# A change to a kernel

A Trainium2 kernel in raw Bass. Each change is traced through the code before it is run; then its result is given, and at the end why.

## The inputs

From the reference program:

~~~python
kernel_name = 'mk_prb_d1_jaxref_r4_b30741'
_drawn_inputs = setup_inputs
def setup_inputs(seed: int=0):
    np.random.seed(seed)
    _w = jnp.asarray
    def _L0_attn_setup():
        import jax, jax.numpy as jnp
        import numpy as np
        import math
        D_MODEL = 256
        NUM_HEADS = 16
        def alibi_slopes(num_heads):
            x = (2 ** 8) ** (1.0 / num_heads)
            return jnp.array([1.0 / x ** (i + 1) for i in range(num_heads)], dtype=jnp.float32)
        key = jax.random.key(seed)
        k1, k2 = jax.random.split(key)
        x = jax.random.normal(k1, (4, 512, D_MODEL), dtype=jnp.float32)
        W_kqv = jax.random.normal(k2, (3 * D_MODEL, D_MODEL), dtype=jnp.float32) * (1.0 / math.sqrt(D_MODEL))
        return {'x': x, 'W_kqv': W_kqv}
    _L0_attn_in = _L0_attn_setup()
    def _L0_ffn_setup():
        import jax, jax.numpy as jnp
        import numpy as np
        B, S, D = (1, 512, 256)
        E, K, F = (8, 2, 352)
        NS = 2
        SCALE = 2.5
        def _swiglu_mlp(x, wg, wu, wd):
            return jax.nn.silu(x @ wg) * (x @ wu) @ wd
        key = jax.random.key(seed)
        ks = jax.random.split(key, 8)
        s = 0.02
        return {'hidden_states': jax.random.normal(ks[0], (B, S, D), jnp.float32), 'gate_w': jax.random.normal(ks[1], (E, D), jnp.float32) * s, 'w_gate': jax.random.normal(ks[2], (E, D, F), jnp.float32) * s, 'w_up': jax.random.normal(ks[3], (E, D, F), jnp.float32) * s, 'w_down': jax.random.normal(ks[4], (E, F, D), jnp.float32) * s, 'sw_gate': jax.random.normal(ks[5], (D, F * NS), jnp.float32) * s, 'sw_up': jax.random.normal(ks[6], (D, F * NS), jnp.float32) * s, 'sw_down': jax.random.normal(ks[7], (F * NS, D), jnp.float32) * s}
    _L0_ffn_in = _L0_ffn_setup()
    _d = {'L0_attn_x': _L0_attn_in['x'], 'L0_attn_W_kqv': _L0_attn_in['W_kqv'], 'L0_ffn_gate_w': _L0_ffn_in['gate_w'], 'L0_ffn_w_gate': _L0_ffn_in['w_gate'], 'L0_ffn_w_up': _L0_ffn_in['w_up'], 'L0_ffn_w_down': _L0_ffn_in['w_down'], 'L0_ffn_sw_gate': _L0_ffn_in['sw_gate'], 'L0_ffn_sw_up': _L0_ffn_in['sw_up'], 'L0_ffn_sw_down': _L0_ffn_in['sw_down']}
    _x0 = _d['L0_attn_x']
    _d['L0_attn_x'] = jax.random.normal(jax.random.fold_in(jax.random.key(seed), 1), (8, 1024, 256), dtype=_x0.dtype)
    del _x0
    return _d
def setup_inputs(seed=0):
    import zlib
    import numpy as np
    out = dict(_drawn_inputs(seed))
    spreads = {}
    factors = {}
    for name, (base, spread) in spreads.items():
        noise = np.random.default_rng([zlib.crc32(name.encode()), seed]).standard_normal(out[name].shape)
        drawn = base * np.exp(spread * noise) if base else spread * noise
        out[name] = jnp.asarray(drawn.astype(out[name].dtype))
    for name, factor in factors.items():
        out[name] = (out[name] * factor).astype(out[name].dtype)
    return out
~~~

## The kernel

This version passes the check below. Parts that the changes do not touch are left out, as marked.

~~~python
from contextlib import ExitStack
import numpy as np
import concourse.bass as bass
from concourse import mybir
F32 = mybir.dt.float32
F32R = mybir.dt.float32r
I32 = mybir.dt.int32
ALU = mybir.AluOpType
ACT = mybir.ActivationFunctionType
AX = mybir.AxisListType
ds = bass.ds
P = 128
B, S, D = 8, 1024, 256
T = B * S
H, HD = 16, 16
E, F = 8, 352
NS = 2
EA = E + NS
KD = D // P
# ... lines 20 to 22 left out
TB = TT // P
# ... lines 24 to 29 left out
GROUPS = B * H // 4
GH = 4
HQ = S // 2
NK = S // P
VW = 32
S1_ROWS = 3 * HD + 2
S2_ROWS = 3 * HD + 3
def hold(eng, sem, value, passed):
    eng.wait_ge(sem, value).then_inc(passed, 1)
class Chain:
    def __init__(self, eng, sem, base=0, passed=None):
        self.eng, self.sem, self.base, self.passed, self.k = eng, sem, base, passed, 0
    def link(self, ins):
        ins.then_inc(self.sem, 1)
        self.k += 1
        if self.passed is None:
            self.eng.wait_ge(self.sem, self.base + self.k)
        else:
            hold(self.eng, self.sem, self.base + self.k, self.passed)
def steps(eng, n, unroll, emit, apart=1, lead=1):
    turns = (n - lead - apart) // unroll
# ... lines 51 to 57 left out
def build(nc, x, wqkv, gate_wt, w_gate, w_up, w_down, sw_gate, sw_up, sw_down, ident_in, tri_in, ali, out):
    with ExitStack() as kernel_ctx:
        def dram(name, shape, dt=F32):
            return nc.dram_tensor(name, shape, dt, kind="Internal").ap()
        scratch = dict(
# ... lines 63 to 68 left out
            base=dram("base_scratch", [T, D]),
            yr=dram("yr_scratch", [MOE_TILES * P, D]),
        )
        def sb(name, shape, dt=F32):
            return kernel_ctx.enter_context(nc.sbuf_tensor(name, shape, dt))
        keep = dict(
            ctx=kernel_ctx,
            ident=sb("ident", [P, P]),
# ... lines 77 to 82 left out
        with ExitStack() as early_ctx:
            def sb(name, shape, dt=F32):
                return early_ctx.enter_context(nc.sbuf_tensor(name, shape, dt))
            keep.update(
                staging=(sb("gu32", [P, KD, GU]), sb("dn32", [P, DN])),
                shared_gu=[sb(f"shared_gu_{h}", [P, KD * NS * GU], F32R) for h in ("hi", "lo")],
                shared_dn=[sb(f"shared_dn_{h}", [P, NS * DN], F32R) for h in ("hi", "lo")],
# ... lines 90 to 100 left out
def load_expert(eng, staging, g, u, d, landed):
    gu32, dn32 = staging
    eng.dma_start(gu32[:, :, 0:F], g.rearrange("(k p) f -> p k f", p=P)).then_inc(landed, 16)
    eng.dma_start(gu32[:, :, F:2 * F], u.rearrange("(k p) f -> p k f", p=P)).then_inc(landed, 16)
    eng.dma_start(dn32[:, 0:2 * D].rearrange("p (c d) -> p c d", c=2),
                  d[0:2 * P].rearrange("(c p) d -> p c d", p=P)).then_inc(landed, 16)
    eng.dma_start(dn32[0:FC[2], 2 * D:3 * D], d[2 * P:F]).then_inc(landed, 16)
def stage(nc, ctx, keep):
    def sb(name, shape, dt=F32):
        return ctx.enter_context(nc.sbuf_tensor(name, shape, dt))
    def ps(name, shape, dt=F32):
        return ctx.enter_context(nc.psum_tensor(name, shape, dt))
    def sem(name):
        return keep["ctx"].enter_context(nc.semaphore(name))
    return sb, ps, sem
def project(nc, keep, scratch, x, wqkv, gate_wt, sw_gate, sw_up, sw_down, ident_in, tri_in, ali):
    with ExitStack() as ctx:
        sb, ps, sem = stage(nc, ctx, keep)
        ident, logits, pick, slot, count, em8 = (keep[k] for k in ("ident", "logits", "pick", "slot", "count", "em8"))
# ... lines 120 to 128 left out
        ve, root, newt, half = sb("ve", [P, TB]), sb("root", [P, TB]), sb("newt", [P, TB]), sb("half", [P, TB])
# ... lines 130 to 144 left out
        block = ctx.enter_context(nc.Block())
        @block.sync
        def _(sp):
            sp.dma_start(w32[:, :, 0:3 * D], wqkv.rearrange("(k p) n -> p k n", p=P)).then_inc(s["w_in"], 16)
            sp.dma_start(w32[:, :, 3 * D:], gate_wt.rearrange("(k p) e -> p k e", p=P)).then_inc(s["w_in"], 16)
            sp.dma_start(ident[:], ident_in).then_inc(s["const_in"], 16)
            sp.dma_start(tri[:], tri_in).then_inc(s["const_in"], 16)
            sp.dma_start(scratch["ali"], ali).then_inc(s["ali_st"], 16)
            for i in range(2):
                sp.sem_inc(s[f"qk_st{i}"], 16)
                sp.sem_inc(s[f"v_st{i}"], 16)
            vr = scratch["v"].rearrange("(n b p) d -> n p b d", p=P, b=TB)
            def tile(n, u, turn, first, last):
                pick_n = (lambda a, m: a[m]) if isinstance(n, int) else (
                    lambda a, m: a[ds(m, 1)].rearrange("o p b d -> p (o b) d"))
                if first:
                    for i in range(NS):
                        cols = slice(i * F, (i + 1) * F)
# ... lines 163 to 177 left out
        def _(pool):
# ... lines 179 to 190 left out
            g.memset(half[:], -0.5).then_inc(s["iota_done"], 1)
# ... lines 192 to 197 left out
            g.iota(keep["token"][:], [[P, NBLK]], base=0, channel_multiplier=1).then_inc(s["iota_done"], 1)
# ... lines 199 to 202 left out
            def power(n):
                hold(pool, s["ve_ready"], n + 1, s["passed"])
                g.tensor_tensor(root[:], ve[:], half[:], ALU.pow).then_inc(s["pow_ready"], 1)
# ... lines 206 to 217 left out
            for i in range(NS):
                for src, hi, lo in parts[i]:
                    g.tensor_tensor(lo, src, hi.bitcast(F32), ALU.subtract).then_inc(s["split"], 1)
            pool.wait_ge(s["split"], 3 * NS)
        @block.vector
        def _(dve):
# ... lines 224 to 226 left out
            def moments(n, u, turn):
                c = Chain(dve, s["dve_ln"], n * LN_LINKS, s["passed"])
                dve.wait_ge(s[f"x_in{u}"], 16 * (turn + 1))
                for b in range(TB):
                    last = v.bn_stats(stats[:, b], x_sb[u][:, b])
                c.link(last)
                for b in range(TB):
                    last = v.bn_aggr(mv[:, b], stats[:, b])
# ... lines 235 to 237 left out
            def normalise(c, n, u, turn):
# ... lines 239 to 245 left out
                for b in range(TB):
                    last = v.tensor_scalar(xn[u][:, b], x_sb[u][:, b], mv[:, b, 0:1], newt[:, b:b + 1],
                                           ALU.subtract, ALU.mult)
                last.then_inc(s["xn_ready"], 1)
# ... lines 250 to 295 left out
            before = p_qk[0][:].rearrange("p (e n) -> p n e", e=E)
# ... lines 297 to 308 left out
        def _(act):
            a = nc.scalar
            def split_x(n, u):
                act.wait_ge(s["xt_ps"], n + 1)
                a.copy(xt_hi[u][:], p_xt[:]).then_inc(s["xt_hi_ok"], 1)
            split_x(0, 0)
            act.wait_ge(s["iota_done"], 7)
            def tile(n, u, turn, first, last):
# ... lines 317 to 324 left out
                for b in range(TB):
                    ins = a.copy(v_out[u][:, b, :, 0:HD], p_v[:, b, 0:D].rearrange("p (h c) -> p h c", h=H))
                ins.then_inc(s["v_ok"], 1)
                a.copy(logits[:, ds(n * TB * E, TB * E)].rearrange("p (b e) -> p b e", b=TB),
                       p_v[:, :, D:D + E]).then_inc(s["g_read"], 1)
                if isinstance(n, int) and n >= NT - NS - 1 and not last:
                    act.wait_ge(s["sw_in"], 64 * NS)
                    for src, hi, lo in parts[n - (NT - NS - 1)]:
                        a.copy(hi, src).then_inc(s["split_hi"], 1)
            steps(act, NT, 2, tile, apart=NS + 1)
        @block.tensor
        def _(pe):
            t = nc.tensor
            pe.wait_ge(s["const_in"], 32)
            def turn_x(n, u):
                pe.wait_ge(s["xn_ready"], n + 1)
                for b in range(TB):
                    for k in range(KD):
                        last = t.transpose(p_xt[:, k, b * P:(b + 1) * P], xn[u][:, b, k * P:(k + 1) * P], ident[:])
                last.then_inc(s["xt_ps"], 1)
            turn_x(0, 0)
            pe.wait_ge(s["dve_pro"], 2)
            def products(dst, lhs, rhs):
                n = 0
                for k in range(KD):
                    for a, b in ((0, 0), (0, 1), (1, 0)):
                        last = t.matmul(dst, lhs[a](k), rhs[b](k), start=(n == 0), stop=(n == 3 * KD - 1))
                        n += 1
                return last
            def tile(n, u, turn, first, last):
# ... lines 355 to 366 left out
                for b in range(TB):
                    ins = products(p_v[:, b, 0:D + E], xs(b), [lambda k, w=w: w[:, k, 2 * D:] for w in (w_hi, w_lo)])
                ins.then_inc(s["v_ps"], 1)
# ... lines 370 to 375 left out
def experts(nc, keep, scratch, x, w_gate, w_up, w_down):
    with ExitStack() as ctx:
        sb, ps, sem = stage(nc, ctx, keep)
        ident, count, em8 = keep["ident"], keep["count"], keep["em8"]
        wgu = [sb(f"wgu_{h}", [P, KD * E * GU], F32R) for h in ("hi", "lo")]
        wdn = [sb(f"wdn_{h}", [P, E * DN], F32R) for h in ("hi", "lo")]
# ... lines 382 to 385 left out
        xt = [[sb(f"xet_{h}{i}", [P, KD, P], F32R) for i in range(2)] for h in ("hi", "lo")]
        gated, h_sb = sb("gated", [P, F]), sb("h_sb", [P, F])
        ht = [[sb(f"ht_{h}{i}", [P, 3, P], F32R) for i in range(2)] for h in ("hi", "lo")]
# ... lines 389 to 394 left out
        base, end, one8 = sb("base", [P, E]), sb("end", [P, E]), sb("one8", [P, E])
# ... lines 396 to 403 left out
        block = ctx.enter_context(nc.Block())
# ... lines 405 to 409 left out
        def io(eng, q, n, src, dst, ids_of=None, residual=None):
            def load(j, u, free):
                if free is not None:
                    eng.wait_ge(q["xt_ps"], free)
                if ids_of is None:
                    eng.dma_start(x_sb[u][:], src[ds(j * P, P)]).then_inc(q[f"x_in{u}"], 16)
                else:
                    blk = eng.value_load(ids_of[0:1, ds(j, 1)], min_val=0, max_val=E * T // P - 1)
                    eng.dma_start(ids[u][:], src[ds(blk * P, P)]).then_inc(q[f"id_in{u}"], 16)
            for i in range(XB):
                eng.sem_inc(q[f"y_st{i}"], 16)
            for j in range(XB - 1):
                load(j, j, None)
            def load_residual(j, u, turn):
                eng.wait_ge(q[f"y_st{u}"], 16 * (turn + 1))
                eng.dma_start(y_sb[u][:], residual[ds(j * P, P)]).then_inc(q[f"r_in{u}"], 16)
# ... lines 426 to 438 left out
            def store(j, u):
                eng.wait_ge(q["y_free"], j + 2)
                eng.dma_start(dst[ds(j * P, P)], y_sb[u][:]).then_inc(q[f"y_st{u}"], 16)
            steps(eng, n, XB, step, apart=XB - 1)
            store(n - 1, (n - 1) % XB)
            for i in range(XB):
                eng.wait_ge(q[f"y_st{i}"], 16 * (n // XB + 1))
# ... lines 446 to 467 left out
        def _(pool):
# ... lines 469 to 482 left out
            for e in range(E):
# ... lines 484 to 486 left out
                for src, hi, lo in parts:
                    g.tensor_copy(hi, src).then_inc(s["split"], 1)
                pool.wait_ge(s["split"], 6 * e + 3)
                for src, hi, lo in parts:
                    g.tensor_tensor(lo, src, hi.bitcast(F32), ALU.subtract).then_inc(s["split"], 1)
# ... lines 492 to 499 left out
        def pe_stream(pe, q, n, subs, gu, dn, gu_off, dn_off):
            t = nc.tensor
            n_exp = NS if subs == NS else E
            def turn_x(j, u, turn):
                pe.wait_ge(q[f"x_in{u}"], 16 * (turn + 1))
                for k in range(KD):
                    last = t.transpose(p_x[:, k], x_sb[u][:, k * P:(k + 1) * P], ident[:])
                last.then_inc(q["xt_ps"], 1)
            def project_up(j, u, off, up):
                i = 0
                for k in range(KD):
                    for a, b in ((0, 0), (0, 1), (1, 0)):
                        ins = t.matmul((p_gate, p_up)[up][:, 0:F], xt[a][u % 2][:, k],
# ... lines 513 to 515 left out
                ins.then_inc(q["up_ps" if up else "gate_ps"], 1)
            def turn_h(job):
                pe.wait_ge(q["h_ok"], job + 1)
                for c, rows in enumerate(FC):
                    ins = t.transpose(p_h[0:rows, c], h_sb[:, c * P:c * P + rows], ident[:])
                ins.then_inc(q["ht_ps"], 1)
            def down(j, sub, par, off):
# ... lines 523 to 526 left out
                for c, rows in enumerate(FC):
                    for a, b in ((0, 0), (0, 1), (1, 0)):
                        last = t.matmul(p_y[:, 0:D], ht[a][par][0:rows, c], dn[b][0:rows, ds(off + c * D, D)],
                                        start=(i == 0 and sub == 0), stop=(i == all_ - 1 and sub == subs - 1))
                        i += 1
                if sub == subs - 1:
                    last.then_inc(q["y_ps"], 1)
# ... lines 534 to 559 left out
        def act_stream(act, q, n, subs):
            a = nc.scalar
            def split_x(j, par):
                act.wait_ge(q["xt_ps"], j + 1)
                a.copy(xt[0][par][:], p_x[:]).then_inc(q["xt_hi"], 1)
            def step(j, u, turn, first, last):
# ... lines 566 to 568 left out
                for sub in range(subs):
# ... lines 570 to 577 left out
                    a.copy(ht[0][jp][0:FC[2], 2], p_h[0:FC[2], 2]).then_inc(q["ht_hi"], 1)
            steps(act, n, XB, step)
        def dve_stream(dve, q, n, subs):
# ... lines 581 to 592 left out
            dve.sem_inc(q["y_free"], 1)
            def step(j, u, turn, first, last):
# ... lines 595 to 611 left out
                if last:
                    finish(j, u, turn)
            steps(dve, n, XB, step)
        @block.sync
        def _(sp):
            io(sp, sh, NBLK, scratch["xn"], scratch["base"], None, x)
# ... lines 618 to 620 left out
        @block.vector
        def _(dve):
# ... lines 623 to 630 left out
            c.link(v.tensor_tensor(base[:], end[:], nt_f[:], ALU.subtract))
            c.link(v.tensor_scalar(adj[:], em8[:], float(T // P), float(T // P * E), ALU.mult, ALU.add))
            c.link(v.tensor_tensor(adj[:], adj[:], base[:], ALU.subtract))
            c.link(v.tensor_scalar(back[:], adj[:], float(-P), None, ALU.mult))
            assert c.k == TILE_LINKS
            dve_stream(dve, sh, NBLK, NS)
            dve_stream(dve, rt, MOE_TILES, 1)
        @block.scalar
# ... lines 639 to 641 left out
        @block.tensor
# ... lines 643 to 650 left out
def attend(nc, keep, scratch, out):
    with ExitStack() as ctx:
        sb, ps, sem = stage(nc, ctx, keep)
        ident, logits, pick, slot, em8 = (keep[k] for k in ("ident", "logits", "pick", "slot", "em8"))
        NB_OP = 3
        PAIRS = GH // 2
        k_op = [sb(f"k_op{i}", [P, PAIRS, S], F32R) for i in range(NB_OP)]
# ... lines 658 to 664 stand in the diff
        rec = sb("rec", [P, 4, GH])
        att = sb("att", [P, 2 * NK, D])
        base_c = [sb(f"base_c{i}", [P, D]) for i in range(2)]
        y_c = [[sb(f"y_c{k}{i}", [P, D]) for i in range(2)] for k in range(2)]
        fin = sb("fin", [P, 3, NK, D])
        slot_i = sb("yslot_i", [P, 2, NBLK], I32)
        col_i = [sb(f"col_i{i}", [P, 2], I32) for i in range(2)]
        col_w = [sb(f"col_w{i}", [P, 2]) for i in range(2)]
        wts = sb("wts", [P, 2, NBLK])
# ... lines 674 to 680 stand in the diff
                 "ex_ok w_ready dve_w pool_c o_st0 o_st1 c_ok base_in0 base_in1 yg_in0 yg_in1 fin_base fin_y "
                 "dve_f fin_ok fin_st")
        s = {n: sem("t_" + n) for n in names.split()}
        k_in = [sem(f"t_k_in{u}") for u in range(NB_OP)]
        v_in = [sem(f"t_v_in{u}") for u in range(NB_OP)]
# ... lines 686 to 720 stand in the diff
        block = ctx.enter_context(nc.Block())
        @block.sync
        def _(sp):
            qk, ali = scratch["qk"], scratch["ali"]
            for i in range(NB_OP):
                sp.wait_ge(s["init"], NB_OP)
                for x in range(2):
                    row = 64 * x + S2_ROWS - 1
                    sp.dma_start(k_op[i][row:row + 1].bitcast(F32),
                                 ali[H:H + 1, 0:1].to_broadcast([1, PAIRS, S])).then_inc(s["ones_in"], 16)
            def load(g, u):
                b, hg = g // (H // GH), g % (H // GH)
                for base, op, parts in ((0, k_op, ((0, 0), (HD, 0), (2 * HD + 2, 1))),
                                        (D, q_op, ((0, 0), (HD, 1), (2 * HD + 2, 0)))):
                    for row, hl in parts:
                        src = (qk[hl][ds(hg * (GH * HD) + base, GH * HD), ds(b * S, S)]
# ... lines 737 to 740 left out
                al = ali[ds(hg * GH, GH)].rearrange("(p x) a t -> x a p t", x=2)
                for x in range(2):
                    r = 64 * x + 2 * HD
                    sp.dma_start(k_op[u][r:r + 2].bitcast(F32), al[x]).then_inc(k_in[u], 16)
                sp.dma_start(v_op[u][:], scratch["v"][ds(b * S, S), ds(hg * (GH * VW), GH * VW)]
                             .rearrange("(k p) c -> p k c", p=P)).then_inc(v_in[u], 16)
            def send_max(g, u, chunks, entry):
                for c in chunks:
                    half, pair = divmod(c, PAIRS)
                    sp.wait_ge(s["s2_read"], entry(c) + 4)
                    for x in range(2):
# ... lines 752 to 758 stand in the diff
            def group(g, u, turn, has_prev, has_next):
                if has_next and not (isinstance(g, int) and g + 2 >= GROUPS):
                    if has_prev:
                        sp.wait_ge(s["pv_done"], g * (2 * NK) + NK)
                    load((g + 2) % GROUPS, (u + 2) % 3)
                entry = lambda c: ring2(g) + turn_entry(c)
                send_max(g, u, [CHUNKS - 1], entry)
                if has_next:
# ... lines 767 to 773 stand in the diff
                sp.wait_ge(s["fin_ok"], half + 1)
                ring = (B - 1) % 2 * NK + 4 * half
                rows = ((B - 1) * NK + 4 * half) * P
                sp.dma_start(out[rows:rows + 4 * P].rearrange("(q p) d -> p q d", p=P),
                             att[:, ring:ring + 4]).then_inc(s["fin_st"], 16)
            sp.wait_ge(s["fin_st"], 32)
        @block.gpsimd
        def _(pool):
            g_ = nc.gpsimd
            for i in range(NB_OP):
                for x in range(2):
                    r = 64 * x + 32
                    g_.memset(q_op[i][r:r + 32].bitcast(F32), 1.0)
# ... lines 787 to 793 left out
            def combine(n, u, turn, ring):
                c = Chain(pool, s["pool_c"], n * CPB + 1, s["passed"])
                pool.dma_start(base_c[u][:], scratch["base"][ds(n * P, P)]).then_inc(s[f"base_in{u}"], 16)
# ... lines 797 to 801 left out
                hold(pool, s[f"base_in{u}"], 16 * (turn + 1), s["passed"])
                hold(pool, s[f"o_st{u}"], 16 * (turn + 1), s["passed"])
                acc = base_c[u]
                c.link(g_.tensor_tensor(acc[:], acc[:], att[:, ds(ring, 1)].rearrange("p o d -> p (o d)"), ALU.add))
                hold(pool, s[f"yg_in{u}"], 32 * (turn + 1), s["passed"])
                for k in range(2):
                    y = y_c[k][u]
                    c.link(g_.tensor_scalar(y[:], y[:], col_w[u][:, k:k + 1], None, ALU.mult))
                    c.link(g_.tensor_tensor(acc[:], acc[:], y[:], ALU.add))
                assert c.k == CPB
                pool.sem_inc(s["c_ok"], 1)
# ... lines 813 to 819 stand in the diff
            first = (B - 1) * NK
            pool.dma_start(fin[:, 0], scratch["base"][first * P:].rearrange("(q p) d -> p q d", p=P)).then_inc(s["fin_base"], 16)
            for q in range(NK):
                for k in range(2):
                    g_.indirect_dma_start(fin[:, 1 + k, q], None, scratch["yr"],
                                          bass.IndirectOffsetOnAxis(slot_i[:, k, first + q:first + q + 1], 0)
                                          ).then_inc(s["fin_y"], 16)
            for i in range(2):
                pool.wait_ge(s[f"o_st{i}"], 16 * ((B - 1) * NK // 2 + 1))
        @block.vector
        def _(dve):
# ... lines 831 to 834 left out
            c.link(v.tensor_reduce(t64[:], lg, AX.X, ALU.max))
            v.tensor_tensor(ex[:], lg, wide(t64), ALU.subtract).then_inc(s["sub_ok"], 1)
            def weights():
                dve.wait_ge(s["ex_ok"], 1)
                c.link(v.tensor_reduce(z64[:], ex[:], AX.X, ALU.add))
# ... lines 840 to 842 left out
                for k in range(2):
                    c.link(v.tensor_tensor(cmp_[:], em, wide(pick[:, k]), ALU.is_equal))
                    c.link(v.tensor_tensor(cmp_[:], cmp_[:], ex[:], ALU.mult))
                    c.link(v.tensor_reduce(wts[:, k], cmp_[:], AX.X, ALU.add))
                c.link(v.tensor_tensor(t64[:], wts[:, 0], wts[:, 1], ALU.add))
                c.link(v.tensor_scalar(t64[:], t64[:], 1e-20, None, ALU.add))
                c.link(v.reciprocal(z64[:], t64[:]))
                for k in range(2):
# ... lines 851 to 873 stand in the diff
                dst = att[:, ds((b % 2) * NK + 4 * half, 4), ds(hg * (GH * HD), GH * HD)]
                v.tensor_tensor(dst.rearrange("p q (h c) -> p q h c", h=GH), ot[:, :, :, 0:HD],
                                rec[:, :, :, None].to_broadcast([P, 4, GH, HD]), ALU.mult).then_inc(s["s1_read"], 1)
            def last_terms():
                cf = Chain(dve, s["dve_f"])
                dve.wait_ge(s["fin_base"], 16)
                dve.wait_ge(s["fin_y"], 16 * 2 * NK)
                for k in range(2):
                    for q in range(NK):
                        n = (B - 1) * NK + q
                        ins = v.scalar_tensor_tensor(fin[:, 0, q], fin[:, 1 + k, q], wts[:, k, n:n + 1],
                                                     fin[:, 0, q], ALU.mult, ALU.add)
                    cf.link(ins)
            def final(half, done):
                ring = (B - 1) % 2 * NK + 4 * half
# ... lines 889 to 926 stand in the diff
            a = nc.scalar
            act.wait_ge(s["sub_ok"], 1)
            a.activation(ex[:], ex[:], ACT.Exp).then_inc(s["ex_ok"], 1)
# ... lines 930 to 1016 stand in the diff
                        pe.wait_ge(k_in[nu], (nt + 1) * (16 * K_LOAD))
                    if l == 0 or l == PAIRS:
# ... lines 1019 to 1055 stand in the diff
    import concourse.bacc as bacc
    from concourse.bass_utils import run_bass_kernel_spmd
    f32 = np.float32
    ratio = (2 ** 8) ** (1.0 / H)
    slopes = np.array([1.0 / ratio ** (i + 1) for i in range(H)], dtype=f32)
    bias = slopes[:, None] * (np.arange(S) - (S - 1)).astype(f32)[None, :]
# ... lines 1062 to 1064 left out
    arrays = {
# ... lines 1066 to 1074 left out
        "ident": np.eye(P, dtype=f32),
# ... lines 1076 to 1079 left out
    args = [nc.dram_tensor(f"in_{k}", a.shape, mybir.dt.from_np(a.dtype), kind="ExternalInput").ap()
            for k, a in arrays.items()]
    out = nc.dram_tensor("out_0", (T, D), F32, kind="ExternalOutput").ap()
    build(nc, *args, out)
    r = run_bass_kernel_spmd(nc, [{f"in_{k}": a for k, a in arrays.items()}], core_ids=[0])
    return r.results[0]["out_0"].reshape(B, S, D)
~~~

## The check

Each version is built for the chip and then run in the instruction-level simulator with its race detector on. The run must end, and the outputs must be finite and agree with the reference within bounds. A version can fail by a data race, a semaphore race, a deadlock, NaN or inf, wrong values, a read of memory that it has not written, or a refusal by the build. The simulator fills memory that was never written with NaN and refuses most reads of bytes that still belong to an earlier tile.

## Change 1, to the kernel above

~~~diff
--- before.py
+++ after.py
@@ -658,7 +658,7 @@
         q_op = [sb(f"q_op{i}", [P, PAIRS, S], F32R) for i in range(NB_OP)]
         v_op = [sb(f"v_op{i}", [P, NK, GH * VW]) for i in range(NB_OP)]
         probs = [sb(f"probs{i}", [P, GH, HQ]) for i in range(4)]
-        part = [sb(f"part{i}", [P, 2, 2, 4]) for i in range(2)]
+        part = [sb(f"part{i}", [P, 16]) for i in range(2)]
         neg = [sb(f"neg{i}", [P, 8], F32R) for i in range(2)]
         m_row = [sb(f"m_row{i}", [8, P], F32R) for i in range(4)]
         o_sb = [sb(f"o_sb{i}", [P, HQ]) for i in range(2)]
@@ -674,7 +674,7 @@
         ex, cmp_ = (fin[:, 0, 2 * i:2 * i + 2].rearrange("p q d -> p (q d)").rearrange("p (n e) -> p n e", e=E)
                     for i in range(2))
         t64, z64 = sb("t64", [P, NBLK]), sb("z64", [P, NBLK])
-        p1 = [ps(f"p1_{i}", [P, 2, 512]) for i in range(2)]
+        p1 = ps("p1", [P, 4, 512])
         p2 = [ps(f"p2_{i}", [P, 512]) for i in range(3)]
         p_o = ps("p_o", [P, HQ])
         names = ("passed ones_in init s1_ps s1_read neg_ok s2_ps s2_read pv_done o_ok rec_ok sub_ok "
@@ -686,35 +686,65 @@
         m_in = [sem(f"t_m_in{c}") for c in range(4)]
         UNITS = 2 * NK * GH
         HALF = UNITS // 2
-        MAX_UNITS = UNITS // 2
-        CHUNK = 8
-        CHUNKS = MAX_UNITS // CHUNK
-        TURN_AT = {2 * CHUNK * c + 22: c for c in range(CHUNKS - 1)}
+        CHUNK = 16
+        CHUNKS = UNITS // CHUNK
+        TURN_AT = {CHUNK * c + 22: c for c in range(CHUNKS - 1)}
         OWN_TURN = 6
-        OUT_COPY, OUT_TURN = 2, 15
-        R1 = MAX_UNITS + 2
+        OUT_TURN = 13
+        BURST, LAG = 3, 7
+        SIDE = HQ // 4
+        R1 = UNITS + 2
         R2 = UNITS + CHUNKS
         K_LOAD = 14
-        def ring1(g, first):
-            return MAX_UNITS if first else g * R1 + (MAX_UNITS - 1)
-        def bank1(first, r):
-            return ((MAX_UNITS if first else MAX_UNITS - 1) + r) % 2
+        def burst_end(g, n):
+            return (g * UNITS + n) % BURST == BURST - 1 or (g == GROUPS - 1 and n == UNITS - 1)
+        def out_slot(g, half):
+            return next(n for n in range(half * HALF + OUT_TURN, UNITS) if burst_end(g, n))
+        def use1(g, n):
+            before = UNITS + (0 if g == 0 else g * R1 - 1)
+            turns = sum(out_slot(g, h) < n for h in range(2) if g or h)
+            return before + (n if g < GROUPS - 1 else 0) + turns
+        def use_out(g, half):
+            return use1(g, out_slot(g, half) + 1) - 1
+        def reads(g):
+            out, n = {}, 0
+            while n < UNITS:
+                two = (n + 1 < UNITS and not burst_end(g, n) and n // CHUNK == (n + 1) // CHUNK
+                       and use1(g, n) % 4 != 3)
+                out[n + two] = 1 + two
+                n += 1 + two
+            return out
+        def quarters():
+            done, spans = 0, {}
+            for m in range(GROUPS * UNITS):
+                if m % BURST == BURST - 1:
+                    upto = max(m - LAG + 1, done)
+                    upto = min(upto, (done // HALF + 1) * HALF)
+                    spans[m] = (done, upto)
+                    done = upto
+            spans[GROUPS * UNITS] = (done, GROUPS * UNITS)
+            return spans
+        def copy_slots():
+            ends = {}
+            for m, (lo, hi) in quarters().items():
+                if hi % HALF == 0 and hi > lo and m < GROUPS * UNITS:
+                    ends[m - 1] = (hi - 1) // UNITS, (hi - 1) // HALF % 2
+            return ends
         def ring2(g):
             return g * R2 + (CHUNKS - 1)
-        def bank2(u, r):
-            return (CHUNKS - 1 + (R2 % 3) * u + r) % 3
+        def use2(g, n):
+            turns = [OWN_TURN] + ([*TURN_AT] if g < GROUPS - 1 else [])
+            return ring2(g) + n + sum(t < n for t in turns)
         def turn_entry(c):
             at = sorted([OWN_TURN, *TURN_AT])
             n = OWN_TURN if c == CHUNKS - 1 else [a for a in TURN_AT if TURN_AT[a] == c][0]
             return n + 1 + at.index(n)
-        assert R1 % 2 == 0
         def groups(eng, emit):
             turns = (GROUPS - 2) // 3
             assert turns * 3 == GROUPS - 2
             emit(0, 0, 0, False, True)
-            with eng.Fori(0, turns) as i:
-                for r in range(3):
-                    emit(i * 3 + (1 + r), (1 + r) % 3, i + (1 + r) // 3, True, True)
+            for g in range(1, GROUPS - 1):
+                emit(g, g % 3, g // 3, True, True)
             emit(GROUPS - 1, (GROUPS - 1) % 3, (GROUPS - 1) // 3, True, False)
         def following(u, turn):
             return (u + 1) % 3, turn + (1 if u == 2 else 0)
@@ -752,7 +782,7 @@
                         r = 64 * x + S2_ROWS - 1
                         sp.dma_start(q_op[u][r:r + 1, pair, half * HQ:(half + 1) * HQ]
                                      .rearrange("o (q c) -> o q c", q=4).bitcast(F32),
-                                     m_row[c][4 * x:4 * x + 4].bitcast(F32)).then_inc(m_in[c], 16)
+                                     m_row[c][4 * (1 - x):4 * (1 - x) + 4].bitcast(F32)).then_inc(m_in[c], 16)
             load(0, 0)
             load(1, 1)
             send_max(0, 0, range(CHUNKS - 1), lambda c: c)
@@ -767,7 +797,7 @@
                     send_max(g + 1, following(u, turn)[0], range(CHUNKS - 1), entry)
             groups(sp, group)
             for i in range(NB_OP):
-                n_loads = len([g for g in range(GROUPS + 1) if g % 3 == i])
+                n_loads = len([g for g in range(GROUPS) if g % 3 == i])
                 sp.wait_ge(k_in[i], n_loads * 16 * K_LOAD)
                 sp.wait_ge(v_in[i], n_loads * 16)
             for half in range(2):
@@ -813,7 +843,7 @@
                 pool.dma_start(out[ds(n * P, P)], acc[:]).then_inc(s[f"o_st{u}"], 16)
             GB = H // GH
             with pool.Fori(0, B - 1) as b:
-                hold(pool, s["s1_read"], b * (GB * R1) + (ring1(GB, False) + CHUNK + 3), s["passed"])
+                hold(pool, s["s1_read"], b * (GB * R1) + (use1(GB, 0) + OUT_TURN + BURST + 5), s["passed"])
                 with pool.Fori(0, NK // 2) as i:
                     for u in range(2):
                         combine(b * NK + i * 2 + u, u, b * (NK // 2) + i, (b % 2) * NK + i * 2 + u)
@@ -851,23 +881,23 @@
                     ins = v.scalar_tensor_tensor(wts[:, k], wts[:, k], ROUTE_SCALE, z64[:], ALU.mult, ALU.mult)
                 ins.then_inc(s["w_ready"], 1)
             dve.sem_inc(s["c_ok"], 2 * NK)
-            dve.sem_inc(s["s1_read"], 2)
-            def max_unit(use, bank, w):
-                c_, r = divmod(w, CHUNK)
-                qb, kh = divmod(r, 2)
-                dve.wait_ge(s["s1_ps"], use + 1)
-                v.tensor_reduce(part[c_ % 2][:, kh, :, qb], p1[bank][:], AX.X, ALU.max,
-                                negate=True).then_inc(s["s1_read"], 1)
+            dve.sem_inc(s["s1_read"], 4)
+            def max_read(use, n, size):
+                c_, r = divmod(n, CHUNK)
+                bank = use % 4
+                dve.wait_ge(s["s1_ps"], use + size)
+                v.tensor_reduce(part[c_ % 2][:, r:r + size], p1[:, bank:bank + size], AX.X, ALU.max,
+                                negate=True).then_inc(s["s1_read"], size)
             def join(c_, done):
                 dve.wait_ge(s["s1_read"], done)
-                pt = part[c_ % 2]
-                v.tensor_tensor(neg[c_ % 2][:], pt[:, 0].rearrange("p x q -> p (x q)"),
-                                pt[:, 1].rearrange("p x q -> p (x q)"), ALU.min).then_inc(s["neg_ok"], 1)
-            def output(g, half, use, bank):
+                pt = part[c_ % 2][:].rearrange("p (q k x) -> p q k x", q=4, k=2)
+                v.tensor_tensor(neg[c_ % 2][:].rearrange("p (x q) -> p q x", x=2), pt[:, :, 0], pt[:, :, 1],
+                                ALU.min).then_inc(s["neg_ok"], 1)
+            def output(g, half, use):
                 x_no = g * 2 + half
                 b, hg = g // (H // GH), g % (H // GH)
                 dve.wait_ge(s["s1_ps"], use + 1)
-                ot = p1[bank][:, 0].rearrange("p (q h c) -> p q h c", q=4, h=GH)
+                ot = p1[:, use % 4].rearrange("p (q h c) -> p q h c", q=4, h=GH)
                 v.reciprocal(rec[:], ot[:, :, :, HD]).then_inc(s["rec_ok"], 1)
                 dve.wait_ge(s["c_ok"], b * NK + NK)
                 dve.wait_ge(s["rec_ok"], x_no + 1)
@@ -889,38 +919,34 @@
                 acc = att[:, ring:ring + 4]
                 dve.wait_ge(s["s1_read"], done)
                 v.tensor_tensor(acc, acc, fin[:, 0, 4 * half:4 * half + 4], ALU.add).then_inc(s["fin_ok"], 1)
-            for w in range(MAX_UNITS):
-                max_unit(w, w % 2, w)
-                if w % CHUNK == CHUNK - 1:
-                    join(w // CHUNK, w + 3)
+            for n in range(1, UNITS, 2):
+                max_read(n - 1, n - 1, 2)
+                if n % CHUNK == CHUNK - 1:
+                    join(n // CHUNK, n + 5)
             weights()
             def group(g, u, turn, has_prev, has_next):
-                base, r, w = ring1(g, not has_prev), 0, 0
+                size = reads(g) if has_next else {}
                 due = None
                 for n in range(UNITS):
-                    if has_next and n % 2:
-                        max_unit(base + r, bank1(not has_prev, r), w)
-                        r += 1
+                    if n in size:
+                        use = use1(g, n) + 1 - size[n]
+                        max_read(use, n + 1 - size[n], size[n])
                         if due is not None:
                             join(*due)
                             due = None
-                        if w % CHUNK == CHUNK - 1:
-                            due = (w // CHUNK, base + (r + 2))
-                        w += 1
-                    if n % HALF == OUT_TURN and (n >= HALF or has_prev):
-                        pg, ph = (g, 0) if n >= HALF else (g - 1, 1)
-                        output(pg, ph, base + r, bank1(not has_prev, r))
-                        r += 1
-                        if not has_next and n >= HALF:
-                            half0 = base + (r + 2)
+                        if n % CHUNK == CHUNK - 1:
+                            due = (n // CHUNK, use + size[n] + 4)
+                    for half in range(2):
+                        if n == out_slot(g, half) and (half or has_prev):
+                            output(*((g, 0) if half else (g - 1, 1)), use_out(g, half))
                     if n == HALF - 1 and not has_next:
                         last_terms()
                 if due is not None:
                     join(*due)
                 if not has_next:
-                    final(0, half0)
-                    output(g, 1, base + r, bank1(not has_prev, r))
-                    final(1, base + (r + 3))
+                    final(0, use_out(g, 1) + 5)
+                    output(g, 1, use_out(g, 1) + 1)
+                    final(1, use_out(g, 1) + 6)
             groups(dve, group)
         @block.scalar
         def _(act):
@@ -930,87 +956,93 @@
             act.sem_inc(s["s2_read"], 3)
             act.sem_inc(s["o_ok"], 1)
             act.sem_inc(s["pv_done"], NK)
-            def row_copy(g, use, bank, c):
+            def row_copy(g, use, c):
                 act.wait_ge(s["s2_ps"], use + 1)
                 if not (isinstance(g, int) and g == 0):
                     act.wait_ge(m_in[c], g * 32)
-                a.copy(m_row[c][:], p2[bank][0:8, 0:P]).then_inc(s["s2_read"], 1)
+                a.copy(m_row[c][:], p2[use % 3][0:8, 0:P]).then_inc(s["s2_read"], 1)
             def output_copy(g, half):
                 act.wait_ge(s["pv_done"], (g * 2 + half) * NK + 2 * NK)
                 a.copy(o_sb[half][:], p_o[:]).then_inc(s["o_ok"], 1)
+            copies = copy_slots()
             for c in range(CHUNKS - 1):
-                row_copy(0, c, c % 3, c)
+                row_copy(0, c, c)
             def group(g, u, turn, has_prev, has_next):
-                base, r = ring2(g), 0
                 for n in range(UNITS):
                     half, kb, h = n // HALF, n % HALF // GH, n % GH
-                    act.wait_ge(s["s2_ps"], base + (r + 1))
+                    use = use2(g, n)
+                    act.wait_ge(s["s2_ps"], use + 1)
                     if h == 0:
                         act.wait_ge(s["pv_done"], g * (2 * NK) + (half * NK + kb - 3 + NK))
-                    a.activation(probs[kb % 4][:, h], p2[bank2(u, r)][:], ACT.Exp).then_inc(s["s2_read"], 1)
-                    r += 1
+                    a.activation(probs[kb % 4][:, h], p2[use % 3][:], ACT.Exp).then_inc(s["s2_read"], 1)
                     if n == OWN_TURN:
-                        row_copy(g, base + r, bank2(u, r), CHUNKS - 1)
-                        r += 1
+                        row_copy(g, use + 1, CHUNKS - 1)
                     elif n in TURN_AT and has_next:
-                        row_copy(g + 1, base + r, bank2(u, r), TURN_AT[n])
-                        r += 1
-                    if n % HALF == OUT_COPY and (n >= HALF or has_prev):
-                        output_copy(*((g, 0) if n >= HALF else (g - 1, 1)))
+                        row_copy(g + 1, use + 1, TURN_AT[n])
+                    if g * UNITS + n in copies:
+                        output_copy(*copies[g * UNITS + n])
                 if not has_next:
                     output_copy(g, 1)
             groups(act, group)
         @block.tensor
         def _(pe):
             t = nc.tensor
-            def max_half(u, bank, w, x):
-                c, r = divmod(w, CHUNK)
+            def max_half(u, use, n):
+                c, r = divmod(n, CHUNK)
                 half, pair = divmod(c, PAIRS)
-                qb, kh = divmod(r, 2)
+                qb, kh, x = r // 4, r // 2 % 2, 1 - r % 2
                 q0 = (4 * half + qb) * P
                 lo = 64 * x
-                return t.matmul(p1[bank][:, x], q_op[u][lo:lo + S1_ROWS, pair, q0:q0 + P],
-                                k_op[u][lo:lo + S1_ROWS, pair, kh * 512:(kh + 1) * 512], start=True, stop=True)
-            def turn_max(done, use, bank, c):
+                t.matmul(p1[:, use % 4], q_op[u][lo:lo + S1_ROWS, pair, q0:q0 + P],
+                         k_op[u][lo:lo + S1_ROWS, pair, kh * 512:(kh + 1) * 512],
+                         start=True, stop=True).then_inc(s["s1_ps"], 1)
+            def turn_max(done, use, c):
                 pe.wait_ge(s["neg_ok"], done)
                 pe.wait_ge(s["s2_read"], use + 1)
-                t.transpose(p2[bank][0:8, 0:P], neg[c % 2][:].bitcast(F32), ident[:]).then_inc(s["s2_ps"], 1)
-            def score(u, bank, n):
+                t.transpose(p2[use % 3][0:8, 0:P], neg[c % 2][:].bitcast(F32), ident[:]).then_inc(s["s2_ps"], 1)
+            def score(u, use, n):
                 half, kb, h = n // HALF, n % HALF // GH, n % GH
                 pair, x = divmod(h, 2)
                 lo = 64 * x
-                t.matmul(p2[bank][:], k_op[u][lo:lo + S2_ROWS, pair, kb * P:(kb + 1) * P],
+                t.matmul(p2[use % 3][:], k_op[u][lo:lo + S2_ROWS, pair, kb * P:(kb + 1) * P],
                          q_op[u][lo:lo + S2_ROWS, pair, half * HQ:(half + 1) * HQ],
                          start=True, stop=True).then_inc(s["s2_ps"], 1)
-            def products(g, u, half, kb, read):
-                pe.wait_ge(s["s2_read"], read)
-                if kb == 0:
-                    pe.wait_ge(s["o_ok"], g * 2 + (half + 1))
-                for h in range(GH):
-                    ins = t.matmul(p_o[32 * h:32 * h + 32], v_op[u][:, kb, VW * h:VW * h + VW], probs[kb % 4][:, h],
-                                   start=(kb == 0), stop=(kb == NK - 1))
-                ins.then_inc(s["pv_done"], 1)
-            def turn_output(g, half, use, bank):
+            def products(lo, hi):
+                while lo < hi:
+                    block, first = divmod(lo, GH)
+                    last = min(hi - block * GH, GH)
+                    g, half, kb = block // (2 * NK), block // NK % 2, block % NK
+                    if first == 0:
+                        pe.wait_ge(s["s2_read"], use2(g, half * HALF + kb * GH + GH - 1) + 4)
+                        if kb == 0:
+                            pe.wait_ge(s["o_ok"], g * 2 + (half + 1))
+                    cols = slice(first * SIDE, last * SIDE)
+                    for h in range(GH):
+                        ins = t.matmul(p_o[32 * h:32 * h + 32, cols], v_op[g % 3][:, kb, VW * h:VW * h + VW],
+                                       probs[kb % 4][:, h, cols], start=(kb == 0 and first == 0), stop=(kb == NK - 1),
+                                       skip_group_check=True)
+                    if last == GH:
+                        ins.then_inc(s["pv_done"], 1)
+                    lo = block * GH + last
+            def turn_output(g, half, use):
                 pe.wait_ge(s["o_ok"], g * 2 + (half + 2))
                 pe.wait_ge(s["s1_read"], use + 1)
                 for q in range(4):
-                    ins = t.transpose(p1[bank][:, 0, q * P:(q + 1) * P], o_sb[half][:, q * P:(q + 1) * P], ident[:])
+                    ins = t.transpose(p1[:, use % 4, q * P:(q + 1) * P], o_sb[half][:, q * P:(q + 1) * P], ident[:])
                 ins.then_inc(s["s1_ps"], 1)
             pe.wait_ge(s["ones_in"], 16 * 2 * NB_OP)
             pe.wait_ge(k_in[0], 16 * K_LOAD)
             pe.wait_ge(s["init"], NB_OP)
-            for w in range(MAX_UNITS):
-                pe.wait_ge(s["s1_read"], w + 1)
-                max_half(0, w % 2, w, 1)
-                max_half(0, w % 2, w, 0).then_inc(s["s1_ps"], 1)
-                if w % CHUNK == 2 and w >= CHUNK:
-                    c = w // CHUNK - 1
-                    turn_max(c + 1, c, c % 3, c)
+            for n in range(UNITS):
+                if n % 2 == 0:
+                    pe.wait_ge(s["s1_read"], n + 2)
+                max_half(0, n, n)
+                if n % CHUNK == 5 and n >= CHUNK:
+                    c = n // CHUNK - 1
+                    turn_max(c + 1, c, c)
+            spans = quarters()
             def group(g, u, turn, has_prev, has_next):
-                b1, r1 = ring1(g, not has_prev), 0
-                b2, r2 = ring2(g), 0
                 nu, nt = following(u, turn)
-                read = {}
                 for n in range(UNITS):
                     half, l = divmod(n, HALF)
                     if has_next and n == 0:
@@ -1019,37 +1051,25 @@
                         pe.wait_ge(m_in[half * PAIRS + l // PAIRS], g * 32 + 32)
                     if n == 0:
                         pe.wait_ge(v_in[u], (turn + 1) * 16)
-                    pe.wait_ge(s["s2_read"], b2 + (r2 + 1))
-                    if has_next and n % 2 == 0:
-                        pe.wait_ge(s["s1_read"], b1 + (r1 + 1))
-                    score(u, bank2(u, r2), n)
-                    read[n] = b2 + (r2 + 4)
-                    r2 += 1
+                    use = use2(g, n)
+                    pe.wait_ge(s["s2_read"], use + 1)
                     if has_next:
-                        ins = max_half(nu, bank1(not has_prev, r1), n // 2, 1 - n % 2)
-                        if n % 2:
-                            ins.then_inc(s["s1_ps"], 1)
-                            r1 += 1
+                        pe.wait_ge(s["s1_read"], use1(g, n) + 1)
+                    score(u, use, n)
+                    if has_next:
+                        max_half(nu, use1(g, n), n)
                         if n in TURN_AT:
-                            turn_max((g + 1) * CHUNKS + (TURN_AT[n] + 1), b2 + r2, bank2(u, r2), TURN_AT[n])
-                            r2 += 1
+                            turn_max((g + 1) * CHUNKS + (TURN_AT[n] + 1), use + 1, TURN_AT[n])
                     if n == OWN_TURN:
-                        turn_max(g * CHUNKS + CHUNKS, b2 + r2, bank2(u, r2), CHUNKS - 1)
-                        r2 += 1
-                    if l == 2 and half == 0 and has_prev:
-                        products(g - 1, (u + 2) % 3, 1, NK - 1, b2 + 2)
-                    elif l % GH == 2 and n != 2:
-                        kb = l // GH - 1
-                        if kb >= 0:
-                            products(g, u, half, kb, read[n - 3])
-                        else:
-                            products(g, u, 0, NK - 1, read[n - 3])
-                    if l == OUT_TURN and (half or has_prev):
-                        turn_output(*((g, 0) if half else (g - 1, 1)), b1 + r1, bank1(not has_prev, r1))
-                        r1 += 1
+                        turn_max(g * CHUNKS + CHUNKS, use + 1, CHUNKS - 1)
+                    if g * UNITS + n in spans:
+                        products(*spans[g * UNITS + n])
+                    for h in range(2):
+                        if n == out_slot(g, h) and (h or has_prev):
+                            turn_output(*((g, 0) if h else (g - 1, 1)), use_out(g, h))
                 if not has_next:
-                    products(g, u, 1, NK - 1, read[UNITS - 1])
-                    turn_output(g, 1, b1 + r1, bank1(not has_prev, r1))
+                    products(*spans[GROUPS * UNITS])
+                    turn_output(g, 1, use_out(g, 1) + 1)
             groups(pe, group)
 def kernel(L0_attn_x, L0_attn_W_kqv, L0_ffn_gate_w, L0_ffn_w_gate, L0_ffn_w_up, L0_ffn_w_down,
            L0_ffn_sw_gate, L0_ffn_sw_up, L0_ffn_sw_down):
~~~

### Trace

1. Hunks in order.
 - `part` becomes [P,16], still 64 bytes per partition.
 - `p1` becomes one four-bank PSUM tensor instead of two two-bank tensors.
 - The constants become CHUNK=16, CHUNKS=4, R1=66, R2=68. New helpers `burst_end`, `out_slot`, `use1`, `use_out`, `reads`, `quarters`, `copy_slots` and `use2` appear, and `groups` is unrolled.
 - `send_max` takes `m_row[c][4 * (1 - x)...]`.
 - `n_loads` counts `range(GROUPS)`.
 - Pool's hold on `s1_read` gets a new value.
 - DVE: `max_read` of one or two banks, a new `join`, `s1_read` seeded with 4.
 - ACT: `use2` indices, and output copies at `copy_slots`.
 - PE: one semaphore increment per max matmul, and `products` over column quarters into `p_o`.

2. Space. `p1` is 4 banks, `p2` 3 and `p_o` 1, so 8 banks as before. SBUF does not grow.

3. Numbering of p1 uses. The prologue takes uses 0..63. Group 0 has 64 maxima and one output (half 0), which is 65, so group 1 starts at 129. `UNITS + g * R1 - 1` gives 64+66-1 = 129. Later groups add 66. In group 31 the maxima vanish and `use_out(31,0)` = before, `use_out(31,1)` = before+1, and the last output takes before+2. For g<31 an output at slot n0 gets the use right after the max of n0. PE issues `max_half`, then `turn_output`, in that order. DVE does `max_read`, then `output`. The numberings agree.

4. Does a two-bank read ever join wrong uses? `two` needs no burst end at n, and every out slot is a burst end, so no output use lies between n and n+1. `use1(g, n) % 4 != 3` keeps `bank:bank+2` inside the tensor, and the chunk test keeps `r:r+2` inside 16 columns. An out slot is always a key in `reads`, because a burst end cannot open a pair. Prologue pairs begin at even uses, banks 0 or 2. Closed.

5. Bank reuse in p1. The seed is 4 and each use adds one, so PE's `wait_ge(s["s1_read"], use1(g, n) + 1)` means uses up to use-4 have been read. In the prologue one wait of n+2 covers uses n and n+1: reads ≥ n-2 covers use n-3. DVE waits `s1_ps` ≥ use+size; PE matmuls complete in order, as the Trainium skill's tensor page states. No bank is written while it is read.

 Could a pair starve PE? The pair holding use-4 ends at use-3 at latest, already issued. No cycle.

6. Is `then_inc(s["s1_read"], size)` with 2 legal on a compute instruction? The Trainium skill's overview says compute semaphores increment by 1. It shows no build rule against a larger amount, and the printed code only uses larger amounts through `sem_inc` and DMAs. All waits are ≥, so the step of two skips nothing needed. This remains a residual refusal risk; nothing printed settles it.

7. Layout of maxima. `max_half` uses qb=r//4, kh=r//2%2, x=1-r%2. `part` viewed `(q k x)` therefore has column x' = 1-x. `join` takes the minimum over k into neg column x'*4+q. The transpose makes that row x'*4+q, and `m_row[c][4 * (1 - x):...]` fetches exactly those rows for x. Shapes: `pt[:, :, 0]` is [P,4,2] and the output view "p q x" is [P,4,2]. Values are right.

8. `join` waits. In the prologue at n=15 done=20, which is 4+16. In a group `due` holds use+size+4, the count after its own read. A chunk ends at n=15 and the join follows the next read at n=16 or 17. PE's turn at n=22 waits for it, having issued past 17. The turns at 38 and 54 follow n=31 and 47 likewise. Chunk 3 is joined after the loop; its turn is n=6 of the next group.

 neg reuse: chunk 0's turn at 22 precedes max 47, which must be read before join 2 rewrites neg[0]. Chunk 3 turns at 6, ahead of the next join on neg[1] after n=31. Both are ordered through `s1_ps`.

9. p2. `use2` counts turns before n; bank use%3. The seed of 3 and `use + 1` free use-3. ACT adds one per exp or row copy in the same sequence. `turn_entry` gives n+1+index, equal to the turn's use. Group 31 only counts OWN_TURN on both sides.

10. Products schedule. At m%3=2, upto=m-6, so the newest quarter is m-7 and its block ends no later than unit m-4, already scored. First trips: m=2 and 5 give empty spans, m=8 gives (0,2): block 0, columns 0:256, start=True. Block 0's last unit 3 is waited through use2(0,3)+4 = 10. m=11 gives (2,5): columns 256:512 of block 0 and 0:128 of block 1. Last: m=2045 leaves done=2039, and the tail is (2039,2048), inside half 1.

11. Does starting only the first columns harm `p_o`? `start=(kb == 0 and first == 0)` clears bits over the whole bank in that quadrant, by the skill's PSUM page. Later columns of kb=0 find clear bits and overwrite; kb>0 adds. Each h has its own quadrant. The cap at `(done // HALF + 1) * HALF` keeps the next half's start out of the current span, and `o_ok` ≥ g*2+half+1 holds it until the ACT copy ends. Correct.

12. Cycle between ACT's copy and PE? For the half ending at unit 64g, done reaches it at n=6..8 and ACT copies after exp n-1. At m=8 PE's score needs use ring2+9-3 = ring2+6, exp 6; the copy comes after exp 7. At m=6 the turn needs exp 4, and the copy comes after exp 5. At m=39 the copy follows the row copy of turn 38, which PE issued earlier. Span m needs only exps up to m-4. PE then raises `pv_done` and ACT proceeds. The output slots, at least 13 and 45, come later than 8 and 40.

13. probs reuse. Block B waits until B-3 blocks are done. When PE needs exp 4B (score about 4B+3), the spans have reached at least 4B-6, above 4B-12. No stall. `o_sb[half]` is rewritten only after 8 blocks that PE issues past the earlier transposes.

14. Loads. In group g the load into buffer (g-1)%3 waits `pv_done` ≥ 16g+8, which with seed 8 means every product of g-1 is done; scores precede those. g is now always an int, so g=30 loads nothing, and 32 loads match `range(GROUPS)`. `row_copy`'s test g==0 still holds only for 0.

15. Pool's hold. The last output of a batch sits at use1+n0+1 with n0≤15, so `s1_read` reaches at most use1+21 when it is written; the constant is 13+3+5 = 21. For n0=13 two more reads arrive later. The slope 4*66 fits and the last b=6 uses group 28. Ordered. The tail: `final(0, use_out+5)` equals 4+use+1, and `final(1, use_out+6)` the next.

16. Weighing. No race, wrong value or cycle appears in the traced places. The riskiest new access is the column-sliced accumulation into `p_o`, closed by `start=(kb == 0 and first == 0)` with the half cap and `o_ok`. The remaining doubt is a builder refusal of an increment of 2 or of `skip_group_check`. The forecast is a pass.

Verdict before the run: it passes the check (chance of passing: 84 in 100).

### Result

The version passed the check. It also gave the right result on a Trainium2 chip.

## Why change 1 passed

A near version deadlocked:

~~~text
DeadlockException: Deadlock detected!
simulate(): machine quiescent with 9 timeline(s) still parked — deadlock:
  Core 0: ACT waits for PE, PE waits for ACT.
  The program has branches, so an instruction said to be still to come may never run.
  Core 0: ACT is stuck at I-8515 (TensorCopy, kernel.py:960): t_pv_done (Sem199) is 31 and must be >= 32. PE I-14162 (Matmult, kernel.py:1014) would add 1, but comes 6 instructions after I-14156, where PE is stuck; 488 more instructions would add to it.
[cut]
~~~

From that version to this one:

~~~diff
--- before.py
+++ after.py
@@ -691,5 +691,5 @@
         TURN_AT = {CHUNK * c + 22: c for c in range(CHUNKS - 1)}
         OWN_TURN = 6
-        OUT_COPY, OUT_TURN = 5, 13
+        OUT_TURN = 13
         BURST, LAG = 3, 7
         SIDE = HQ // 4
@@ -725,4 +725,10 @@
             spans[GROUPS * UNITS] = (done, GROUPS * UNITS)
             return spans
+        def copy_slots():
+            ends = {}
+            for m, (lo, hi) in quarters().items():
+                if hi % HALF == 0 and hi > lo and m < GROUPS * UNITS:
+                    ends[m - 1] = (hi - 1) // UNITS, (hi - 1) // HALF % 2
+            return ends
         def ring2(g):
             return g * R2 + (CHUNKS - 1)
@@ -959,4 +965,5 @@
                 act.wait_ge(s["pv_done"], (g * 2 + half) * NK + 2 * NK)
                 a.copy(o_sb[half][:], p_o[:]).then_inc(s["o_ok"], 1)
+            copies = copy_slots()
             for c in range(CHUNKS - 1):
                 row_copy(0, c, c)
@@ -973,6 +980,6 @@
                     elif n in TURN_AT and has_next:
                         row_copy(g + 1, use + 1, TURN_AT[n])
-                    if n % HALF == OUT_COPY and (n >= HALF or has_prev):
-                        output_copy(*((g, 0) if n >= HALF else (g - 1, 1)))
+                    if g * UNITS + n in copies:
+                        output_copy(*copies[g * UNITS + n])
                 if not has_next:
                     output_copy(g, 1)
~~~

The tightest place is ACT's copy of `p_o`, which waits on `pv_done` while PE waits on ACT's reads of `p2`. In the near version the copy stood at `n % HALF == OUT_COPY`, with OUT_COPY 5.

The message has `t_pv_done` at 31, needing 32. That value belongs to g=1, half 0, copied after exp 37 of group 1, m=101. That half ends at unit 96. The span at m=101 reaches 95; only m=104 reaches 96. Before it PE issues score 102, the turn at n=38, score 103 and score 104. Score 104 stands three `p2` uses after score 102, so it needs exp 102, which ACT has not reached. Likely PE I-14156 is that wait; the message does not name its operand.

`copy_slots` derives the copy from the spans: `ends[m - 1]` puts it after exp 103, past the exp 102 that score 104 needs. At n=6, 7, 8, 38, 39 and 40 PE's wait likewise asks for no ACT read behind the copy.

The deciding rule comes from the code: a wait must not precede, on its own engine, the increment its producer needs. The pass on the chip agrees.

The trace in hindsight. The forecast was right. Step 12 decided it: "ACT copies after exp n-1", with the m=8 numbers correct (score 8 needs exp 6). It worked m=6, 8 and 39 and skipped n=7, 38 and 40; n=40 is the position where the near version stopped.

Step 13 is false in "the spans have reached at least 4B-6". For B=26 that is 98, but the half cap stops m=104 at 96. The need is 4B-12 = 92, so its conclusion stands. Step 10's "upto=m-6" leaves out the same cap (m=104 gives 96, not 98); the cap only lowers the value, so its bound of unit m-4 stands.

The result settles step 6's doubt about the increment of 2, and step 16's about `skip_group_check`: both are accepted. Steps 7, 8, 11 and 15 recount correctly. No step rested on left-out lines.

To carry over. When a consumer's copy is placed by a fixed index while the producer's work is batched, find for each batch phase the unit where the last piece is issued, then count the ring slots, inserted turns included, that the producer must first get back from the consumer.
